# A change to a kernel

A Trainium2 kernel in raw Bass. Each change is traced through the code before it is run; then its result is given, and at the end why.

## The inputs

From the reference program:

~~~python
kernel_name = 'mk_adaln_ffn_d1_seqx_r2_9873a9'
~~~

The reference program's inputs, by name, type and shape:

~~~text
x: float32 [8, 512, 2048]
itok_B_3_7: int32 [8]
L0_cond_A: float32 [8, 2048, 16]
L0_cond_B: float32 [8, 16, 2048]
L0_ffn_weight: float32 [2048, 2048]
L0_ffn_bias: float32 [2048]
L0_ffn_gate_w: float32 [8, 2048]
L0_ffn_in_channel_scale: float32 [8, 2048]
L0_ffn_out_channel_scale: float32 [8, 2048]
~~~

## The kernel

This version passes the check below.

~~~python
from contextlib import ExitStack
import concourse.bass as bass
from concourse import mybir
P = 128
F32 = mybir.dt.float32
F16 = mybir.dt.float16
BF16 = mybir.dt.bfloat16
I32 = mybir.dt.int32
FP8 = mybir.dt.float8e4
ALU = mybir.AluOpType
ACT = mybir.ActivationFunctionType
AX = mybir.AxisListType
def adaln_ffn(nc, x, ids, lora_a, lora_b, weight, bias, gate_w, ics, ocs, out):
    NB, S, H = x.shape
    NA, O, R = lora_a.shape
    E = gate_w.shape[0]
    C = H // P
    T = S // P
    QW = 512
    Q = O // QW
    CQ = C // Q
    RE = R * E
    BW = R + E
    CT = 32
    PARTS = 3
    K2 = PARTS * PARTS * E
    UN = Q * T
    WT = O // P
    HALF = C // 2
    OSB = 4
    NPRE = 3
    XTB = 4
    assert CQ * CT == P and BW <= CT and XTB == CQ
    assert RE == P and NA * R == P and H == O and Q * CQ == C and CQ == T == 4 and NB == 8
    x_v = x.rearrange("b (t p) h -> b p t h", p=P)
    out_v = out.rearrange("b (t p) h -> b p t h", p=P)
    a_v = lora_a.rearrange("a (p c) r -> p a (c r)", c=C)
    w_v = weight.rearrange("(w p) h -> w p h", p=P)
    gate_v = gate_w.rearrange("e (p c) -> p e c", c=C)
    ics_v = ics.rearrange("e (p c) -> p e c", c=C)
    with ExitStack() as ctx:
        def sb(name, shape, dt):
            return ctx.enter_context(nc.sbuf_tensor(name, shape, dt))
        def ps(name, shape, dt):
            return ctx.enter_context(nc.psum_tensor(name, shape, dt))
        def sem(name):
            return ctx.enter_context(nc.semaphore(name))
        wt = sb("sign_w_T", [P, C // 2, O], F16)
        wt8 = wt[:].bitcast(FP8).rearrange("p c (o b) -> p c b o", b=2)
        xb = sb("x_rows", [P, 2, T, H], F32)
        bc = sb("bx_weights", [P, C, NA, R], F32)
        bcur = sb("bx_logit_weights_now", [P, 2, C, CT], F32)
        acol = sb("a_cols", [P, NA, C, R], F32)
        icss = sb("in_scale_scaled", [P, E, C], F32)
        icsb = sb("in_scale_entry", [P, E * C], F32)
        gate = sb("gate_cols", [P, E, C], F32)
        g = sb("g_parts", [P, 2, 2, C, RE], F16)
        gtmp = sb("g_full", [P, 2, CQ, RE], F32)
        m = sb("m_rows", [P, O], F32)
        xT = sb("x_T", [P, XTB, T, P], F32)
        biasb = sb("bias_rows", [P, O], F32)
        oparts = sb("out_scale_stack", [K2, O], BF16)
        pT = sb("p_T", [P, 2, T, P], F32)
        rT = sb("r_T", [K2, 2, T, P], BF16)
        scaled = sb("scaled", [P, OSB, QW], F32)
        sgn = scaled[:].rearrange("p n q -> p (n q)")[:, 0:H // 2].bitcast(FP8).rearrange("p (n h) -> p n h", n=2)
        sgnw = scaled[:].rearrange("p n q -> p (n q)")[:, 0:H // 2].bitcast(F16).rearrange("p (n h) -> p n h", n=2)
        brows = m
        achunks = bc[:].rearrange("p c a w -> p (c a w)")[:, 0:C * P].rearrange("p (c n) -> p c n", c=C)
        ident = sb("ident", [P, P], F32)
        ident16 = sb("ident16", [P, P], F16)
        identb = sb("identb", [P, P], BF16)
        rw = sb("b_to_logits", [P, NA, E], F32)
        ga = sb("gate_a", [P, E], F32)
        diag = sb("adapter_diag", [P, NA], F32)
        absmax = sb("absmax", [P, NA + 1], F32)
        rowmax = sb("rowmax", [NA + 1, 2], F32)
        pow2 = sb("pow2", [P, NA + 1], F32)
        upscale = sb("upscale", [P, NA + 1], F32)
        unscale = sb("unscale", [P, NA], F32)
        unow = sb("unscale_now", [P, 2], F32)
        idrow = sb("id_row", [1, NB], I32)
        number = sb("number", [1, NB], I32)
        numberf = sb("number_f", [1, NB], F32)
        idf = sb("id_f", [1, NB], F32)
        key = sb("key", [1, NB], F32)
        pairs = sb("pairs", [1, 3, NB, NB], F32)
        rank = sb("rank", [1, NB], F32)
        sortedf = sb("sorted_f", [1, 2, NB], F32)
        order = sb("order", [1, NB], I32)
        adapter = sb("adapter", [1, NB], I32)
        isnew = sb("is_new", [1, NB], I32)
        mx = sb("logit_max", [P, T], F32)
        sm = sb("exp_sum", [P, T], F32)
        rs = sb("exp_sum_inv", [P, T], F32)
        rt = sb("routing", [P, T, E], F32)
        rparts = sb("routing_parts", [P, T, PARTS, PARTS, E], BF16)
        pn = sb("p_rows", [P, T, R, E], F32)
        ofull = pT[:, 0, 0, :]
        op16 = [pT[:, 0, 1 + i, 0:P // 2].bitcast(BF16) for i in range(PARTS)]
        accs = pn[:].rearrange("p t r e -> p (t r e)")
        fold = sb("tile_fold", [P, BW], F32)
        folds = sb("tile_folds", [P, NA, BW], F32)
        foldnow = sb("tile_fold_now", [P, 2, BW], F32)
        spread = sb("rank_spread", [P, CT], F32)
        psM = ps("ps_m", [P, QW], F32)
        psT = ps("ps_x_T", [P, 2, QW], F32)
        psPre = ps("ps_pre", [P, NPRE, QW], F32)
        psOs = ps("ps_oscale", [P, QW], F32)
        psP = ps("ps_p_T", [P, T, P], F32)
        psA = psP[:].rearrange("p t n -> p (t n)")
        psM2 = [psM[:], psPre[:, NPRE - 1]]
        psB = [*psM2, psT[:, 0], psT[:, 1]]
        acc = psA[:, 0:T * BW].rearrange("p (t w) -> p t w", t=T)
        spare = [psA[:, T * BW + i * T * E:T * BW + (i + 1) * T * E].rearrange("p (t e) -> p t e", t=T) for i in range(3)]
        ex, rtp, rd = spare
        psR = psT[:, 0, 0:QW // 2].bitcast(BF16).rearrange("p (t n) -> p t n", t=T)
        psMax = psPre[:, 1, 0:P]
        psR0 = psOs[:, 0:QW // 2].bitcast(BF16).rearrange("p (t n) -> p t n", t=T)
        psW = [psPre[:, 0].bitcast(F16).rearrange("p (c n) -> p c n", c=HALF),
               psOs[:].bitcast(F16).rearrange("p (c n) -> p c n", c=HALF)]
        ids_in = sem("ids_in")
        number_ok = sem("number_ok")
        sort_step = sem("sort_step")
        order_ok = sem("order_ok")
        gate_in = sem("gate_in")
        ics_in = sem("ics_in")
        bias_in = sem("bias_in")
        ocs_in = sem("ocs_in")
        a_in = sem("a_in")
        b_in = sem("b_in")
        w_in = [sem(f"w_in{i}") for i in range(4)]
        x_in = [[sem(f"x_in{i}_{q}") for q in range(Q)] for i in range(2)]
        stored = [[sem(f"stored{i}_{q}") for q in range(Q)] for i in range(2)]
        osplit = sem("osplit")
        ostack_in = sem("ostack_in")
        ident_ok = sem("ident_ok")
        opart_ok = sem("opart_ok")
        max_ok = sem("max_ok")
        amax_done = sem("amax_done")
        rowpow_ok = sem("rowpow_ok")
        powmm_done = sem("powmm_done")
        achunks_ok = sem("achunks_ok")
        bcur_zero = sem("bcur_zero")
        fold_ok = sem("fold_ok")
        gcols_ok = sem("gcols_ok")
        gtiles_done = sem("gtiles_done")
        gtiles_ok = sem("gtiles_ok")
        ga_done = sem("ga_done")
        prep = sem("prep")
        rw_ok = sem("rw_ok")
        scale_ok = sem("scale_ok")
        ics_scaled = sem("ics_scaled")
        icsb_ok = sem("icsb_ok")
        gfold_done = sem("gfold_done")
        spread_ok = sem("spread_ok")
        btr_done = sem("btr_done")
        bt_ok = sem("bt_ok")
        folds_ok = sem("folds_ok")
        sign_ok = sem("sign_ok")
        wtr_done = sem("wtr_done")
        wt_ok = sem("wt_ok")
        bcur_ok = sem("bcur_ok")
        gfull_ok = sem("gfull_ok")
        ghigh_ok = sem("ghigh_ok")
        glow_ok = sem("glow_ok")
        xtr_done = sem("xtr_done")
        xT_ok = sem("xT_ok")
        bx_done = sem("bx_done")
        acc_ok = sem("acc_ok")
        fold_done = sem("fold_done")
        m_done = sem("m_done")
        m_ok = sem("m_ok")
        chain = sem("chain")
        exp_in = sem("exp_in")
        exp_ok = sem("exp_ok")
        rp_ok = sem("rp_ok")
        pr_done = sem("pr_done")
        pT_ok = sem("pT_ok")
        rT_ok = sem("rT_ok")
        pre_done = sem("pre_done")
        os_done = sem("os_done")
        oscale_ok = sem("oscale_ok")
        mul_done = sem("mul_done")
        xbias_ok = sem("xbias_ok")
        out_ok = sem("out_ok")
        pool_out_ok = sem("pool_out_ok")
        block = ctx.enter_context(nc.Block())
        FIRST = {1: 5, 2: 7, 3: 8, 4: 10, 5: 11, 6: 12, 7: 14, 11: 16, 12: 17, 13: 18, 14: 19}
        SECOND = {0: 4, 1: 6, 3: 9, 6: 13, 7: 15}
        assert sorted([*FIRST.values(), *SECOND.values()]) == list(range(CQ, C + CQ))
        GROUP = {1: 0, 3: 1, 6: 2, 8: 3}
        FOLD = 8
        TAKE = FOLD + 1
        PTR = UN - 1
        GSLOT = {8: 0, 9: 1, 12: 2, 14: 3}
        SOFT = {FOLD: ([], ["max"]), FOLD + 1: (["shift"], []), FOLD + 2: (["sum"], ["inverse", "routing"]),
                FOLD + 3: (["rows", "part 0"], ["rest 0", "part 1"]), FOLD + 4: (["rest 1", "part 2"], [])}
        SOFTMAX_OPS = [op for s in sorted(SOFT) for ops in SOFT[s] for op in ops]
        X_LOAD = {3: 0, 5: 1, 8: 2, 11: 3}
        EVAC = {4: [0, 1], 5: [2, 3], 6: [4, 5], **{w: [w - 1] for w in range(7, WT)}}
        SPLIT = {1: 0, 2: 1, 3: 2, 4: 3, **{8 + n: Q + n for n in range(Q)}}
        M_PARTS = {12: [8, 9], 13: [10], 14: [11], 15: []}
        POOL_T = 2
        def bank(k, s):
            return k.at(UN, s) % NPRE
        M_CHUNKS = {1: range(0, 5), 2: range(5, 10), 3: range(10, C)}
        def dve_tiles(s):
            return sum(i % T != POOL_T for i in range(s + 1))
        def unit(table, s, ahead, ahead2):
            u = table.get(s)
            return None if u is None or not (ahead if u < C else ahead2) else u
        class Step:
            def __init__(self, k):
                self.k, self.par = k, k % 2
            def at(self, per, c):
                return per * self.k + c
            def half(self, per, c):
                return self.k // 2 * per + c
        def entries(body):
            for k in range(NB):
                body(Step(k), k < NB - 1, k < NB - 2)
        @block.sync
        def _(sp):
            def entry(dram, k):
                at = order[0:1, k:k + 1] if isinstance(k, int) else order[0:1, bass.ds(k, 1)]
                b = sp.value_load(at, min_val=0, max_val=NB - 1)
                return dram[bass.ds(b, 1)].rearrange("b p t h -> (b p) t h")
            def load_x(src, par, q):
                sp.dma_start(xb[:, par, :, q * QW:(q + 1) * QW],
                             src[:, :, q * QW:(q + 1) * QW]).then_inc(x_in[par][q], 16)
            sp.dma_start(idrow[:], ids.rearrange("(a b) -> a b", a=1)).then_inc(ids_in, 16)
            sp.dma_start(icss[:], ics_v).then_inc(ics_in, 16)
            sp.dma_start(acol[:].rearrange("p a c r -> p a (c r)"), a_v).then_inc(a_in, 16)
            sp.dma_start(gate[:], gate_v).then_inc(gate_in, 16)
            for w in range(WT):
                if w == 1:
                    sp.dma_start(brows[:], lora_b.rearrange("a r i -> (a r) i")).then_inc(b_in, 16)
                if w == 3:
                    sp.wait_ge(order_ok, 3)
                    first = entry(x_v, 0)
                if w in X_LOAD:
                    load_x(first, 0, X_LOAD[w])
                if w == 4:
                    sp.dma_start(ofull, ocs.rearrange("e (j n) -> (e j) n", n=P)).then_inc(ocs_in, 16)
                if w >= 4:
                    sp.wait_ge(sign_ok, w - 3)
                sp.dma_start(xb[:, 1, w % 4, :], w_v[w]).then_inc(w_in[w % 4], 16)
            sp.dma_start(biasb[:], bias.rearrange("(a o) -> a o", a=1).broadcast_to([P, O])).then_inc(bias_in, 16)
            sp.wait_ge(opart_ok, 3)
            for i in range(PARTS):
                for jj in range(PARTS):
                    row = (i * PARTS + jj) * E
                    sp.dma_start(oparts[row:row + E, :].rearrange("e (j n) -> e j n", n=P),
                                 op16[jj]).then_inc(ostack_in, 16)
            sp.wait_ge(sign_ok, WT)
            second = entry(x_v, 1)
            for q in range(Q):
                load_x(second, 1, q)
            def last_block(k, here, q):
                for t in range(T):
                    if q == Q - 1 or t == T - 1:
                        sp.wait_ge(out_ok, k.at(UN, OSB + dve_tiles(T * q + t)))
                        if t >= POOL_T:
                            sp.wait_ge(pool_out_ok, q + 1)
                    if q == Q - 1:
                        sp.dma_start(here[:, t:t + 1, q * QW:(q + 1) * QW],
                                     xb[:, k.par, t:t + 1, q * QW:(q + 1) * QW]).then_inc(stored[k.par][q], 16)
                if q < Q - 1:
                    sp.dma_start(here[:, :, q * QW:(q + 1) * QW],
                                 xb[:, k.par, :, q * QW:(q + 1) * QW]).then_inc(stored[k.par][q], 16)
            def body(k, ahead, ahead2):
                here = entry(out_v, k.at(1, 0))
                after = entry(x_v, k.at(1, 2)) if ahead2 else None
                for q in range(Q):
                    if not ahead:
                        last_block(k, here, q)
                        continue
                    sp.wait_ge(out_ok, k.at(UN, OSB + T * (q + 1)))
                    sp.dma_start(here[:, :, q * QW:(q + 1) * QW],
                                 xb[:, k.par, :, q * QW:(q + 1) * QW]).then_inc(stored[k.par][q], 16)
                    if ahead2:
                        sp.wait_ge(stored[k.par][q], k.half(16, 16))
                        load_x(after, k.par, q)
            entries(body)
            for par in range(2):
                for q in range(Q):
                    split = par == 1 and q == Q - 1
                    sp.wait_ge(stored[par][q], 16 * (NB // 2 + (T - 1 if split else 0)))
        @block.gpsimd
        def _(pool):
            nc.gpsimd.memset(ident[:], 0.0).then_inc(ident_ok, 1)
            pool.wait_ge(ident_ok, 1)
            nc.gpsimd.affine_select(out=ident[:], in_=ident[:], compare_op=ALU.not_equal, fill=1.0, base=0,
                                    pattern=[[-1, P]], channel_multiplier=1).then_inc(ident_ok, 1)
            pool.wait_ge(ident_ok, 2)
            nc.gpsimd.tensor_copy(ident16[:], ident[:]).then_inc(ident_ok, 1)
            nc.gpsimd.tensor_copy(identb[:], ident[:]).then_inc(ident_ok, 1)
            nc.gpsimd.iota(number[:], pattern=[[1, NB]], base=0, channel_multiplier=0).then_inc(number_ok, 1)
            nc.gpsimd.memset(bcur[:], 0.0).then_inc(bcur_zero, 1)
            for jj in range(CQ):
                sl = slice(jj * CT, jj * CT + BW)
                if jj == 0:
                    nc.gpsimd.tensor_copy(fold[:], ident[:, sl]).then_inc(fold_ok, 1)
                else:
                    pool.wait_ge(fold_ok, jj)
                    nc.gpsimd.tensor_tensor(fold[:], fold[:], ident[:, sl], ALU.add).then_inc(fold_ok, 1)
            pool.wait_ge(fold_ok, CQ)
            nc.gpsimd.tensor_copy(folds[:, :, 0:R], fold[:, 0:R].unsqueeze(1).broadcast_to([P, NA, R])).then_inc(fold_ok, 1)
            pool.wait_ge(gate_in, 16)
            pool.wait_ge(bcur_zero, 1)
            nc.gpsimd.tensor_copy(bcur[:, 0, :, 0:E], gate[:].rearrange("p e c -> p c e")).then_inc(gcols_ok, 1)
            pool.wait_ge(scale_ok, 1)
            nc.gpsimd.tensor_tensor(icss[:], icss[:], upscale[:, NA:NA + 1].unsqueeze(2).broadcast_to([P, E, C]),
                                    ALU.mult).then_inc(ics_scaled, 1)
            pool.wait_ge(ics_scaled, 1)
            def adapter_of(k):
                at = adapter[0:1, k:k + 1] if isinstance(k, int) else adapter[0:1, bass.ds(k, 1)]
                return pool.value_load(at, min_val=0, max_val=NA - 1)
            def scale_for(a, count, before):
                if before is not None:
                    pool.wait_ge(gfull_ok, before)
                nc.gpsimd.tensor_tensor(icsb[:], icss[:].rearrange("p e c -> p (e c)"),
                                        upscale[:, bass.ds(a, 1)].broadcast_to([P, E * C]), ALU.mult).then_inc(icsb_ok, 1)
                pool.wait_ge(icsb_ok, count)
            def g_full(a, grp):
                cols = acol[:, bass.ds(a, 1)].rearrange("p a c r -> p (a c) r")[:, grp * CQ:(grp + 1) * CQ, :]
                nc.gpsimd.tensor_tensor(gtmp[:, grp % 2].rearrange("p c (r e) -> p c r e", e=E),
                                        cols.unsqueeze(3).broadcast_to([P, CQ, R, E]),
                                        icsb[:].rearrange("p (e c) -> p c e", e=E)[:, grp * CQ:(grp + 1) * CQ]
                                        .unsqueeze(2).broadcast_to([P, CQ, R, E]), ALU.mult).then_inc(gfull_ok, 1)
            def take_weights(a, par):
                nc.gpsimd.tensor_copy(foldnow[:, par], folds[:, bass.ds(a, 1)].rearrange("p a w -> p (a w)")).then_inc(bcur_ok, 1)
                nc.gpsimd.tensor_copy(bcur[:, par, :, 0:R],
                                      bc[:, :, bass.ds(a, 1), :].rearrange("p c a w -> p c (a w)")).then_inc(bcur_ok, 1)
                nc.gpsimd.tensor_copy(unow[:, par:par + 1], unscale[:, bass.ds(a, 1)]).then_inc(bcur_ok, 1)
            pool.wait_ge(order_ok, 3)
            a01 = [adapter_of(0), adapter_of(1)]
            for b in range(2):
                for grp in range(Q):
                    if grp == 0:
                        scale_for(a01[b], b + 1, Q * b if b else None)
                    if 4 * b + grp >= 2:
                        pool.wait_ge(glow_ok, 4 * b + grp - 1)
                    g_full(a01[b], grp)
                    if 4 * b + grp == 3:
                        pool.wait_ge(folds_ok, 1)
                        pool.wait_ge(fold_ok, CQ + 1)
                        take_weights(a01[0], 0)
                        take_weights(a01[1], 1)
            def add_bias(par, q):
                for t in range(T):
                    xs = xb[:, par, t, q * QW:(q + 1) * QW]
                    nc.gpsimd.tensor_tensor(xs, xs, biasb[:, q * QW:(q + 1) * QW], ALU.add).then_inc(xbias_ok, 1)
            pool.wait_ge(bias_in, 16)
            for q in range(Q):
                pool.wait_ge(xtr_done, CQ * (q + 1))
                add_bias(0, q)
            def body(k, ahead, ahead2):
                if ahead2:
                    a = adapter_of(k.at(1, 2))
                def next_g(grp):
                    if not ahead2:
                        return
                    if grp == 0:
                        pool.wait_ge(glow_ok, 2 * Q)
                        scale_for(a, k.at(1, 3), k.at(Q, 2 * Q))
                    g_full(a, grp)
                def next_low(grp):
                    if not ahead2:
                        return
                    sl = slice(grp * CQ, (grp + 1) * CQ)
                    pool.wait_ge(ghigh_ok, k.at(Q, 2 * Q + grp + 1))
                    nc.gpsimd.tensor_tensor(g[:, k.par, 1, sl, :], gtmp[:, grp % 2], g[:, k.par, 0, sl, :],
                                            ALU.subtract).then_inc(glow_ok, 1)
                    if grp + 2 < Q:
                        pool.wait_ge(glow_ok, k.at(Q, 2 * Q + grp + 1))
                def next_bias(q):
                    if not ahead:
                        return
                    pool.wait_ge(xtr_done, k.at(C, C + CQ * (q + 1)))
                    add_bias(1 - k.par, q)
                next_g(0)
                next_g(1)
                next_bias(0)
                next_bias(1)
                next_bias(2)
                next_low(0)
                next_g(2)
                next_low(1)
                next_g(3)
                if ahead2:
                    pool.wait_ge(oscale_ok, k.at(UN, 2))
                    take_weights(a, k.par)
                next_low(2)
                next_low(3)
                next_bias(3)
                if not ahead:
                    pool.wait_ge(xbias_ok, k.at(UN, UN))
                    for q in range(Q):
                        s = T * q + POOL_T
                        pool.wait_ge(mul_done, k.at(UN, s + OSB + 1))
                        xs = xb[:, k.par, POOL_T, q * QW:(q + 1) * QW]
                        nc.gpsimd.tensor_tensor(xs, xs, scaled[:, s % OSB], ALU.add).then_inc(pool_out_ok, 1)
            entries(body)
        @block.scalar
        def _(act):
            def g_high(par, grp):
                nc.scalar.activation(g[:, par, 0, grp * CQ:(grp + 1) * CQ, :], gtmp[:, grp % 2], ACT.Copy).then_inc(ghigh_ok, 1)
            def evac_x(u, tr, free):
                act.wait_ge(xtr_done, tr)
                if free is not None:
                    act.wait_ge(bx_done, free)
                nc.scalar.activation(xT[:, u % XTB], psT[:, u % 2, :].rearrange("p (t n) -> p t n", t=T), ACT.Copy).then_inc(xT_ok, 1)
            def evac_m(par, q, src=psM[:]):
                return nc.scalar.activation(m[:, q * QW:(q + 1) * QW], src, ACT.Copy, scale=unow[:, par:par + 1])
            def exps(count):
                act.wait_ge(exp_in, count)
                nc.scalar.activation(ex[:], ex[:], ACT.Exp).then_inc(exp_ok, 1)
            def evac_acc(count):
                act.wait_ge(bx_done, count)
                nc.scalar.activation(accs, psA, ACT.Copy).then_inc(acc_ok, 1)
            def evac_pr(par, count, psR=psR):
                act.wait_ge(pr_done, count)
                nc.scalar.activation(pT[:, par], psP[:], ACT.Copy).then_inc(pT_ok, 1)
                nc.scalar.activation(rT[:, par], psR[0:K2], ACT.Copy).then_inc(rT_ok, 1)
            for w in range(WT):
                act.wait_ge(w_in[w % 4], 16 * (w // 4 + 1))
                if w >= 2:
                    act.wait_ge(wtr_done, w - 1)
                nc.scalar.activation(sgn[:, w % 2, :], xb[:, 1, w % 4, :], ACT.Sign, saturate=False).then_inc(sign_ok, 1)
                for u in EVAC.get(w, []):
                    evac_x(u, u + 1, u // CQ if u >= XTB else None)
                if w in SPLIT:
                    n = SPLIT[w]
                    act.wait_ge(gfull_ok, n + 1)
                    g_high(n // Q, n % Q)
                if w >= 8 and w % 4 == 0:
                    if w == 8:
                        act.wait_ge(btr_done, Q)
                        act.wait_ge(bcur_ok, 6)
                    q = w // 4 - 2
                    act.wait_ge(m_done, q + 1)
                    evac_m(0, q, psM2[q % 2]).then_inc(m_ok, 1)
            evac_x(C - 1, C, Q - 1)
            evac_acc(Q)
            act.wait_ge(m_done, Q - 1)
            evac_m(0, Q - 2, psM2[(Q - 2) % 2]).then_inc(m_ok, 1)
            exps(1)
            evac_x(C, C + 1, Q)
            evac_x(C + 1, C + 2, Q)
            act.wait_ge(m_done, Q)
            evac_m(0, Q - 1, psM2[(Q - 1) % 2]).then_inc(m_ok, 1)
            nc.scalar.activation(scaled[0:1, 0, 0:1], ident[0:1, 0:1], ACT.Copy).then_inc(oscale_ok, 1)
            act.wait_ge(ostack_in, 16 * K2 // E)
            evac_pr(0, 1, psR0)
            for u in (C + 2, C + 3):
                evac_x(u, u + 1, Q)
            def body(k, ahead, ahead2):
                if ahead:
                    k1 = k.at(1, 1)
                    at = isnew[0:1, k1:k1 + 1] if isinstance(k1, int) else isnew[0:1, bass.ds(k1, 1)]
                    new = act.value_load(at, min_val=0, max_val=1)
                for s in range(UN):
                    q, t = divmod(s, T)
                    if ahead and s == FOLD:
                        evac_acc(k.at(Q, 2 * Q))
                    if ahead and s == FOLD + 2:
                        exps(k.at(1, 2))
                    u = unit(FIRST, s, ahead, ahead2)
                    if u is not None:
                        evac_x(u, k.at(C, C + u + 1), k.at(Q, Q + u // CQ))
                    if ahead and s == PTR:
                        evac_pr(1 - k.par, k.at(1, 2))
                    if ahead and q >= 1 and t == 0:
                        with act.If(new == 1):
                            act.wait_ge(os_done, k.at(UN, s + 1))
                            evac_m(1 - k.par, q - 1)
                    act.wait_ge(os_done, k.at(UN, s + 1))
                    if not ahead and s >= OSB and t == POOL_T:
                        act.wait_ge(pool_out_ok, q)
                    else:
                        act.wait_ge(mul_done, k.at(UN, s + 1))
                    nc.scalar.activation(scaled[:, s % OSB, :], psOs[:], ACT.Copy).then_inc(oscale_ok, 1)
                    u = unit(SECOND, s, ahead, ahead2)
                    if u is not None:
                        evac_x(u, k.at(C, C + u + 1), k.at(Q, Q + u // CQ))
                    if ahead2 and s - 1 in GSLOT:
                        grp = GSLOT[s - 1]
                        act.wait_ge(gfull_ok, k.at(Q, 2 * Q + grp + 1))
                        g_high(k.par, grp)
                    if ahead and s == UN - 1:
                        with act.If(new == 1):
                            act.wait_ge(pre_done, k.at(UN, s + 1))
                            evac_m(1 - k.par, Q - 1)
            act.wait_ge(order_ok, 3)
            entries(body)
        @block.vector
        def _(dve):
            V = nc.vector
            def sort_entries():
                steps_done = [0]
                def link(i):
                    steps_done[0] += 1
                    i.then_inc(sort_step, 1)
                    dve.wait_ge(sort_step, steps_done[0])
                def along(a):
                    return a.unsqueeze(1).broadcast_to([1, NB, NB])
                def across(a):
                    return a.unsqueeze(2).broadcast_to([1, NB, NB])
                dve.wait_ge(number_ok, 1)
                dve.wait_ge(ids_in, 16)
                V.tensor_copy(idf[:], idrow[:])
                link(V.tensor_copy(numberf[:], number[:]))
                link(V.scalar_tensor_tensor(out=key[:], in0=idf[:], scalar=float(NB), in1=numberf[:],
                                            op0=ALU.mult, op1=ALU.add))
                link(V.tensor_tensor(pairs[:, 0], along(key[:]), across(key[:]), ALU.is_lt))
                link(V.tensor_reduce(rank[:], pairs[:, 0], AX.X, ALU.add))
                link(V.tensor_tensor(pairs[:, 0], along(rank[:]), across(numberf[:]), ALU.is_equal))
                V.tensor_tensor(pairs[:, 1], pairs[:, 0], along(numberf[:]), ALU.mult)
                link(V.tensor_tensor(pairs[:, 2], pairs[:, 0], along(idf[:]), ALU.mult))
                link(V.tensor_reduce(sortedf[:], pairs[:, 1:3], AX.X, ALU.add))
                V.tensor_copy(order[:], sortedf[:, 0]).then_inc(order_ok, 1)
                V.tensor_copy(adapter[:], sortedf[:, 1]).then_inc(order_ok, 1)
                V.tensor_tensor(isnew[:, 1:NB], sortedf[:, 1, 1:NB], sortedf[:, 1, 0:NB - 1],
                                ALU.not_equal).then_inc(order_ok, 1)
            def split_oscale():
                dve.wait_ge(ocs_in, 16)
                V.tensor_copy(op16[0], ofull).then_inc(opart_ok, 1)
                dve.wait_ge(opart_ok, 1)
                V.tensor_tensor(ofull, ofull, op16[0], ALU.subtract).then_inc(osplit, 1)
                dve.wait_ge(osplit, 1)
                V.tensor_copy(op16[1], ofull).then_inc(opart_ok, 1)
                dve.wait_ge(opart_ok, 2)
                V.tensor_tensor(op16[2], ofull, op16[1], ALU.subtract).then_inc(opart_ok, 1)
            def evac_w(w):
                dve.wait_ge(wtr_done, w + 1)
                V.tensor_copy(wt[:, :, w * P:(w + 1) * P], psW[w % 2]).then_inc(wt_ok, 1)
            def g_low(par, grp, count):
                dve.wait_ge(ghigh_ok, count)
                sl = slice(grp * CQ, (grp + 1) * CQ)
                V.tensor_tensor(g[:, par, 1, sl, :], gtmp[:, grp % 2], g[:, par, 0, sl, :], ALU.subtract).then_inc(glow_ok, 1)
            sort_entries()
            dve.wait_ge(ics_in, 16)
            V.tensor_reduce(absmax[:, NA:NA + 1], icss[:].rearrange("p e c -> p (e c)"), AX.X, ALU.max,
                            apply_absolute_value=True).then_inc(max_ok, 1)
            dve.wait_ge(a_in, 16)
            V.tensor_reduce(absmax[:, 0:NA], acol[:].rearrange("p a c r -> p a (c r)"), AX.X, ALU.max,
                            apply_absolute_value=True).then_inc(max_ok, 1)
            V.tensor_copy(achunks.rearrange("p c (a r) -> p a c r", a=NA), acol[:]).then_inc(achunks_ok, 1)
            dve.wait_ge(ident_ok, 4)
            V.memset(spread[:, R:CT], 0.0).then_inc(spread_ok, 1)
            V.tensor_reduce(spread[:, 0:R], ident[:].rearrange("p (a r) -> p r a", r=R), AX.X, ALU.add).then_inc(spread_ok, 1)
            V.tensor_reduce(diag[:], ident[:].rearrange("p (a r) -> p a r", r=R), AX.X, ALU.add).then_inc(prep, 1)
            dve.wait_ge(amax_done, 1)
            V.tensor_reduce(rowmax[:, 0:1], psMax[0:NA + 1, :], AX.X, ALU.max).then_inc(prep, 1)
            dve.wait_ge(prep, 2)
            V.tensor_scalar(rowmax[:, 0:1], rowmax[:, 0:1], 2.0 ** -100, None, ALU.max).then_inc(prep, 1)
            dve.wait_ge(prep, 3)
            V.tensor_scalar(rowmax[:, 1:2].bitcast(I32), rowmax[:, 0:1].bitcast(I32), 0x7F800000, None,
                            ALU.bitwise_and).then_inc(rowpow_ok, 1)
            dve.wait_ge(powmm_done, 1)
            V.tensor_copy(pow2[:], psMax[:, 0:NA + 1]).then_inc(prep, 1)
            dve.wait_ge(prep, 4)
            V.reciprocal(upscale[:], pow2[:]).then_inc(prep, 1)
            V.tensor_scalar(unscale[:], pow2[:, 0:NA], pow2[:, NA:NA + 1], 2.0 ** -13, ALU.mult, ALU.mult).then_inc(prep, 1)
            dve.wait_ge(prep, 5)
            V.tensor_scalar(upscale[:, 0:NA], upscale[:, 0:NA], 2.0 ** 7, None, ALU.mult).then_inc(prep, 1)
            V.tensor_scalar(upscale[:, NA:NA + 1], upscale[:, NA:NA + 1], 2.0 ** 6, None, ALU.mult).then_inc(scale_ok, 1)
            evac_w(0)
            dve.wait_ge(gtiles_done, 1)
            V.tensor_copy(accs[:, 0:P], psA[:, 0:P]).then_inc(gtiles_ok, 1)
            def evac_bt(n):
                dve.wait_ge(btr_done, n + 1)
                V.tensor_copy(bc[:, n * CQ:(n + 1) * CQ, :, :],
                              psB[n].rearrange("p (c a r) -> p c a r", c=CQ, a=NA)).then_inc(bt_ok, 1)
            evac_bt(0)
            evac_bt(1)
            dve.wait_ge(ga_done, 1)
            V.tensor_copy(ga[:], psP[:, 0, 0:E]).then_inc(prep, 1)
            dve.wait_ge(prep, 8)
            V.tensor_tensor(rw[:], ga[:].unsqueeze(1).broadcast_to([P, NA, E]),
                            diag[:].unsqueeze(2).broadcast_to([P, NA, E]), ALU.mult).then_inc(rw_ok, 1)
            evac_bt(2)
            evac_bt(3)
            evac_w(1)
            dve.wait_ge(gfold_done, 1)
            V.tensor_copy(folds[:, :, R:BW], psA[:, 0:NA * E].rearrange("p (a e) -> p a e", a=NA)).then_inc(folds_ok, 1)
            g_low(0, 0, 1)
            evac_w(2)
            g_low(0, 1, 2)
            CH = 9
            def softmax(b, op):
                def after(c):
                    dve.wait_ge(chain, b(CH, c))
                logits, bx = acc[:, :, R:BW], acc[:, :, 0:R]
                def parts(i, src):
                    return V.tensor_copy(rparts[:, :, i], src[:].unsqueeze(2).broadcast_to([P, T, PARTS, E]))
                if op == "max":
                    dve.wait_ge(fold_done, b(1, 1))
                    V.tensor_reduce(mx[:], logits, AX.X, ALU.max).then_inc(chain, 1)
                if op == "shift":
                    after(1)
                    V.tensor_tensor(ex[:], logits, mx[:].unsqueeze(2).broadcast_to([P, T, E]),
                                    ALU.subtract).then_inc(exp_in, 1)
                if op == "sum":
                    dve.wait_ge(exp_ok, b(1, 1))
                    V.tensor_reduce(sm[:], ex[:], AX.X, ALU.add).then_inc(chain, 1)
                if op == "inverse":
                    after(2)
                    V.reciprocal(rs[:], sm[:]).then_inc(chain, 1)
                if op == "routing":
                    after(3)
                    V.tensor_tensor(rt[:], ex[:], rs[:].unsqueeze(2).broadcast_to([P, T, E]), ALU.mult).then_inc(chain, 1)
                    V.tensor_tensor(rtp[:], ex[:], rs[:].unsqueeze(2).broadcast_to([P, T, E]), ALU.mult).then_inc(chain, 1)
                if op == "rows":
                    after(4)
                    V.tensor_tensor(pn[:], bx.unsqueeze(3).broadcast_to([P, T, R, E]),
                                    rt[:].unsqueeze(2).broadcast_to([P, T, R, E]), ALU.mult).then_inc(rp_ok, 1)
                if op == "part 0":
                    after(5)
                    parts(0, rtp).then_inc(chain, 1)
                if op == "rest 0":
                    after(6)
                    V.tensor_tensor(rd[:], rtp[:], rparts[:, :, 0, 0, :], ALU.subtract).then_inc(chain, 1)
                if op == "part 1":
                    after(7)
                    parts(1, rd).then_inc(chain, 1)
                if op == "rest 1":
                    after(8)
                    V.tensor_tensor(rd[:], rd[:], rparts[:, :, 1, 0, :], ALU.subtract).then_inc(chain, 1)
                if op == "part 2":
                    after(9)
                    parts(2, rd).then_inc(rp_ok, 1)
            for w in range(3, WT):
                evac_w(w)
                if w == 6:
                    split_oscale()
                if w in SPLIT:
                    n = SPLIT[w]
                    g_low(n // Q, n % Q, n + 1)
            fixed = lambda per, c: c
            for op in SOFTMAX_OPS:
                softmax(fixed, op)
            def body(k, ahead, ahead2):
                nxt = lambda per, c: k.at(per, per + c)
                def add_tile(s):
                    q, t = divmod(s, T)
                    if not ahead and t == POOL_T:
                        return
                    dve.wait_ge(mul_done, k.at(UN, s + OSB + 1))
                    dve.wait_ge(xbias_ok, k.at(UN, s + 1))
                    xs = xb[:, k.par, t, q * QW:(q + 1) * QW]
                    V.tensor_tensor(xs, psPre[:, bank(k, s)], xs, ALU.add).then_inc(out_ok, 1)
                for s in range(UN):
                    q, t = divmod(s, T)
                    first, second = SOFT.get(s, ([], [])) if ahead else ([], [])
                    dve.wait_ge(pre_done, k.at(UN, s + 1))
                    dve.wait_ge(oscale_ok, k.at(UN, s + 2))
                    pre, by = psPre[:, bank(k, s)], scaled[:, s % OSB]
                    to = by if not ahead and t == POOL_T else pre
                    V.tensor_tensor(to, pre, by, ALU.mult).then_inc(mul_done, 1)
                    for op in first:
                        softmax(nxt, op)
                    add_tile(s)
                    for op in second:
                        softmax(nxt, op)
            V.memset(mx[:, 0:1], 0.0).then_inc(out_ok, OSB)
            V.memset(mx[:, 1:2], 0.0).then_inc(mul_done, OSB)
            entries(body)
        @block.tensor
        def _(pe):
            mm = nc.tensor.matmul
            def transpose_x(u, par, loaded, free):
                if loaded is not None:
                    pe.wait_ge(x_in[par][u // CQ], loaded)
                if free is not None:
                    pe.wait_ge(xT_ok, free)
                for t in range(T):
                    i = nc.tensor.transpose(psT[:, u % 2, t * P:(t + 1) * P], xb[:, par, t, u * P:(u + 1) * P],
                                            ident[:])
                i.then_inc(xtr_done, 1)
            def product_x(grp, par, ready):
                pe.wait_ge(xT_ok, ready)
                for jj in range(CQ):
                    i = mm(psA[jj * CT:(jj + 1) * CT, :], bcur[:, par, grp * CQ + jj, :],
                           xT[:, jj].rearrange("p t n -> p (t n)"), start=(grp == 0), stop=(grp == Q - 1))
                i.then_inc(bx_done, 1)
            def fold_tiles(ready, par):
                pe.wait_ge(acc_ok, ready)
                for t in range(T):
                    i = mm(acc[:, t, :], accs[:, t * P:(t + 1) * P], foldnow[:, par], start=True, stop=True)
                i.then_inc(fold_done, 1)
            def product_m(q, chunks, par, to=psM[:]):
                for c in chunks:
                    for part in range(2):
                        i = mm(to, g[:, par, part, c, :], wt8[:, c // 2, c % 2, q * QW:(q + 1) * QW],
                               start=(c == 0 and part == 0), stop=(c == C - 1 and part == 1))
                return i
            def transpose_pr(ready, free, psR=psR):
                pe.wait_ge(rp_ok, ready)
                if free is not None:
                    pe.wait_ge(xT_ok, free)
                for t in range(T):
                    nc.tensor.transpose(psP[:, t, :], pn[:, t].rearrange("p r e -> p (r e)"), ident[:])
                for t in range(T):
                    i = nc.tensor.transpose(psR[0:K2, t, :], rparts[:, t].rearrange("p i j e -> p (i j e)"), identb[:])
                i.then_inc(pr_done, 1)
            def transpose_w(w):
                pe.wait_ge(sign_ok, w + 1)
                if w >= 2:
                    pe.wait_ge(wt_ok, w - 1)
                for c in range(HALF):
                    i = nc.tensor.transpose(psW[w % 2][:, c, :], sgnw[:, w % 2, c:H // 2:HALF], ident16[:])
                i.then_inc(wtr_done, 1)
            pe.wait_ge(ident_ok, 4)
            pe.wait_ge(max_ok, 2)
            mm(psMax[0:NA + 1, :], absmax[:], ident[:], start=True, stop=True).then_inc(amax_done, 1)
            pe.wait_ge(rowpow_ok, 1)
            mm(psMax[:, 0:NA + 1], rowmax[:, 1:2].broadcast_to([NA + 1, P]), ident[0:NA + 1, 0:NA + 1],
               start=True, stop=True).then_inc(powmm_done, 1)
            pe.wait_ge(gcols_ok, 1)
            pe.wait_ge(achunks_ok, 1)
            for c in range(C):
                jj = c % CQ
                i = mm(psA[jj * CT:(jj + 1) * CT, 0:P], bcur[:, 0, c, :], achunks[:, c, :], start=(c < CQ), stop=(c >= C - CQ))
            i.then_inc(gtiles_done, 1)
            transpose_w(0)
            pe.wait_ge(b_in, 16)
            for c in range(C):
                i = nc.tensor.transpose(psB[c // CQ][:, (c % CQ) * P:(c % CQ + 1) * P], brows[:, c * P:(c + 1) * P],
                                        ident[:])
                if c % CQ == CQ - 1:
                    i.then_inc(btr_done, 1)
            pe.wait_ge(gtiles_ok, 1)
            pe.wait_ge(fold_ok, CQ)
            mm(psA[:, 0:E], accs[:, 0:P], fold[:, 0:E], start=True, stop=True).then_inc(ga_done, 1)
            transpose_w(1)
            pe.wait_ge(rw_ok, 1)
            pe.wait_ge(spread_ok, 2)
            for jj in range(CQ):
                i = mm(psA[jj * CT:(jj + 1) * CT, 0:NA * E], spread[:], rw[:].rearrange("p a e -> p (a e)"),
                       start=True, stop=True)
            i.then_inc(gfold_done, 1)
            transpose_w(2)
            transpose_w(3)
            transpose_x(0, 0, 16, None)
            transpose_x(1, 0, None, None)
            def transpose_x0(u):
                transpose_x(u, 0, 16 if u % CQ == 0 else None, u - 1)
            def transpose_x1(u):
                transpose_x(u, 1, 16 if u == 0 else None, C + u - 1)
            for w in range(4, WT + 4):
                if 7 <= w < WT:
                    transpose_x0(w)
                if w < WT:
                    transpose_w(w)
                for n in M_PARTS.get(w, [w - 4]):
                    q, t = divmod(n, T)
                    if t == 0:
                        pe.wait_ge(wt_ok, T * (q + 1))
                        if q == 0:
                            pe.wait_ge(bt_ok, 2)
                    if q == 0:
                        pe.wait_ge(glow_ok, t + 1)
                    if t == 0 and q >= 2:
                        pe.wait_ge(m_ok, q - 1)
                    i = product_m(q, range(t * CQ, (t + 1) * CQ), 0, psM2[q % 2])
                    if t == T - 1:
                        i.then_inc(m_done, 1)
                if w == 5:
                    pe.wait_ge(bcur_ok, 3)
                    product_x(0, 0, CQ)
                if w in (2 * CQ, 3 * CQ, C - 1):
                    grp = Q - 1 if w == C - 1 else w // CQ - 1
                    product_x(grp, 0, CQ * (grp + 1))
                for u in {4: [2, 3], 5: [4, 5], 6: [6]}.get(w, []):
                    transpose_x0(u)
                if w == WT + 2:
                    transpose_x1(0)
                    transpose_x1(1)
                if w == WT:
                    fold_tiles(1, 0)
            transpose_pr(2, None, psR0)
            transpose_x1(2)
            transpose_x1(3)
            pe.wait_ge(m_ok, Q)
            pe.wait_ge(order_ok, 3)
            pe.wait_ge(ostack_in, 16 * K2 // E)
            def body(k, ahead, ahead2):
                def wait_pre(s):
                    u = s - NPRE
                    if ahead or u < 0:
                        pe.wait_ge(out_ok, k.at(UN, OSB + u + 1))
                    elif u % T == POOL_T:
                        pe.wait_ge(mul_done, k.at(UN, OSB + u + 1))
                    else:
                        pe.wait_ge(out_ok, k.at(UN, OSB + dve_tiles(u)))
                def slots(new):
                    for s in range(UN):
                        q, t = divmod(s, T)
                        sl = slice(q * QW, (q + 1) * QW)
                        def transpose(table):
                            u = unit(table, s, ahead, ahead2)
                            if u is None:
                                return
                            if u < C:
                                loaded = k.half(16, 16 + 16 * k.par) if u % CQ == 0 else None
                                transpose_x(u, 1 - k.par, loaded, k.at(C, C + u - 1))
                            else:
                                loaded = k.half(16, 32) if u == C else None
                                transpose_x(u - C, k.par, loaded, k.at(C, C + u - 1))
                        if ahead and s in GROUP:
                            if GROUP[s] == 0:
                                pe.wait_ge(bcur_ok, k.at(3, 6))
                            product_x(GROUP[s], 1 - k.par, k.at(C, C + CQ * (GROUP[s] + 1)))
                        transpose(FIRST)
                        if ahead and s == PTR:
                            transpose_pr(k.at(2, 4), k.at(C, 2 * C + CQ - 1) if ahead2 else None)
                        if ahead and s == UN - 1:
                            with pe.If(new == 1):
                                product_m(q, M_CHUNKS[t], 1 - k.par)
                        if s == 0:
                            pe.wait_ge(pT_ok, k.at(1, 1))
                            pe.wait_ge(rT_ok, k.at(1, 1))
                        pe.wait_ge(oscale_ok, k.at(UN, s + 1))
                        mm(psOs[:], rT[:, k.par, t, :], oparts[:, sl], start=True, stop=True).then_inc(os_done, 1)
                        wait_pre(s)
                        mm(psPre[:, bank(k, s)], pT[:, k.par, t, :], m[:, sl], start=True, stop=True).then_inc(pre_done, 1)
                        transpose(SECOND)
                        if ahead and t >= 1 and s < UN - 1:
                            if s == 1:
                                pe.wait_ge(glow_ok, k.at(Q, 2 * Q))
                            with pe.If(new == 1):
                                product_m(q, M_CHUNKS[t], 1 - k.par)
                        if ahead and s == FOLD:
                            fold_tiles(k.at(1, 2), 1 - k.par)
                if ahead:
                    k1 = k.at(1, 1)
                    at = isnew[0:1, k1:k1 + 1] if isinstance(k1, int) else isnew[0:1, bass.ds(k1, 1)]
                    new = pe.value_load(at, min_val=0, max_val=1)
                    slots(new)
                else:
                    slots(None)
            entries(body)
_INS = ['x', 'itok_B_3_7', 'L0_cond_A', 'L0_cond_B', 'L0_ffn_weight', 'L0_ffn_bias', 'L0_ffn_gate_w',
        'L0_ffn_in_channel_scale', 'L0_ffn_out_channel_scale']
def kernel(**inputs):
    import numpy as _np
    import concourse.bacc as _bacc
    from concourse import mybir as _mybir
    from concourse.bass_utils import run_bass_kernel_spmd as _run
    nc = _bacc.Bacc("TRN2", target_bir_lowering=False, num_devices=1, dynamic_dma_scratch_size=1024)
    arrays, args = {}, []
    for name in _INS:
        a = _np.ascontiguousarray(inputs[name])
        arrays[f"in_{name}_dram"] = a
        args.append(nc.dram_tensor(f"in_{name}_dram", a.shape, _mybir.dt.from_np(a.dtype), kind="ExternalInput").ap())
    shape = inputs['x'].shape
    args.append(nc.dram_tensor("out_0_dram", shape, _mybir.dt.float32, kind="ExternalOutput").ap())
    adaln_ffn(nc, *args)
    r = _run(nc, [arrays], core_ids=[0])
    return r.results[0]["out_0_dram"]
~~~

## The check

Each version is built for the chip and then run in the instruction-level simulator with its race detector on. The run must end, and the outputs must be finite and agree with the reference within bounds. A version can fail by a data race, a semaphore race, a deadlock, NaN or inf, wrong values, a read of memory that it has not written, or a refusal by the build. The simulator fills memory that was never written with NaN and refuses most reads of bytes that still belong to an earlier tile.

## Change 1, to the kernel above

~~~diff
--- before.py
+++ after.py
@@ -28,7 +28,8 @@
     WT = O // P
     HALF = C // 2
     OSB = 4
-    NPRE = 3
+    NPRE = 2
+    NOS = 2
     XTB = 4
     assert CQ * CT == P and BW <= CT and XTB == CQ
     assert RE == P and NA * R == P and H == O and Q * CQ == C and CQ == T == 4 and NB == 8
@@ -106,7 +107,7 @@
         psM = ps("ps_m", [P, QW], F32)
         psT = ps("ps_x_T", [P, 2, QW], F32)
         psPre = ps("ps_pre", [P, NPRE, QW], F32)
-        psOs = ps("ps_oscale", [P, QW], F32)
+        psOs = ps("ps_oscale", [P, NOS, QW], F32)
         psP = ps("ps_p_T", [P, T, P], F32)
         psA = psP[:].rearrange("p t n -> p (t n)")
         psM2 = [psM[:], psPre[:, NPRE - 1]]
@@ -115,10 +116,10 @@
         spare = [psA[:, T * BW + i * T * E:T * BW + (i + 1) * T * E].rearrange("p (t e) -> p t e", t=T) for i in range(3)]
         ex, rtp, rd = spare
         psR = psT[:, 0, 0:QW // 2].bitcast(BF16).rearrange("p (t n) -> p t n", t=T)
-        psMax = psPre[:, 1, 0:P]
-        psR0 = psOs[:, 0:QW // 2].bitcast(BF16).rearrange("p (t n) -> p t n", t=T)
+        psMax = psOs[:, 1, 0:P]
+        psR0 = psOs[:, 0, 0:QW // 2].bitcast(BF16).rearrange("p (t n) -> p t n", t=T)
         psW = [psPre[:, 0].bitcast(F16).rearrange("p (c n) -> p c n", c=HALF),
-               psOs[:].bitcast(F16).rearrange("p (c n) -> p c n", c=HALF)]
+               psOs[:, 0].bitcast(F16).rearrange("p (c n) -> p c n", c=HALF)]
         ids_in = sem("ids_in")
         number_ok = sem("number_ok")
         sort_step = sem("sort_step")
@@ -481,7 +482,7 @@
                         act.wait_ge(pool_out_ok, q)
                     else:
                         act.wait_ge(mul_done, k.at(UN, s + 1))
-                    nc.scalar.activation(scaled[:, s % OSB, :], psOs[:], ACT.Copy).then_inc(oscale_ok, 1)
+                    nc.scalar.activation(scaled[:, s % OSB, :], psOs[:, k.at(UN, s) % NOS], ACT.Copy).then_inc(oscale_ok, 1)
                     u = unit(SECOND, s, ahead, ahead2)
                     if u is not None:
                         evac_x(u, k.at(C, C + u + 1), k.at(Q, Q + u // CQ))
@@ -823,8 +824,9 @@
                         if s == 0:
                             pe.wait_ge(pT_ok, k.at(1, 1))
                             pe.wait_ge(rT_ok, k.at(1, 1))
-                        pe.wait_ge(oscale_ok, k.at(UN, s + 1))
-                        mm(psOs[:], rT[:, k.par, t, :], oparts[:, sl], start=True, stop=True).then_inc(os_done, 1)
+                        if k.at(UN, s) >= NOS:
+                            pe.wait_ge(oscale_ok, k.at(UN, s))
+                        mm(psOs[:, k.at(UN, s) % NOS], rT[:, k.par, t, :], oparts[:, sl], start=True, stop=True).then_inc(os_done, 1)
                         wait_pre(s)
                         mm(psPre[:, bank(k, s)], pT[:, k.par, t, :], m[:, sl], start=True, stop=True).then_inc(pre_done, 1)
                         transpose(SECOND)
~~~

### Trace

1. The hunks in order.
 - Constants: `NPRE` 3 to 2, new `NOS = 2`.
 - `psOs` grows from one bank to `[P, NOS, QW]`. `psPre` shrinks to two banks, so `psM2[1]` and `psB[1]`, both `psPre[:, NPRE - 1]`, become psPre bank 1.
 - `psMax` moves to psOs bank 1. `psR0` and `psW[1]` sit in psOs bank 0.
 - ScalarE's evacuation reads `psOs[:, k.at(UN, s) % NOS]`.
 - TensorE's wait goes from `oscale_ok >= k.at(UN, s + 1)` to `>= k.at(UN, s)`, skipped for the first two slots. The matmul target alternates.

2. Space and legality. Before: psM 1, psT 2, psPre 3, psOs 1, psP 1, in all 8 banks. Now: 1 + 2 + 2 + 2 + 1 = 8. Each `psOs[:, i]` is [128, 512] fp32, 2048 bytes, so one matmul output fits one bank. `Step.k` is a Python int, so the index is static. The F16 view of bank 0 has 1024 elements, split as 8 by 128, as before. The build has nothing new to refuse here.

3. Do the moved startup views collide? psMax is written twice by TensorE and read by VectorE; `amax_done`, `rowpow_ok` and `powmm_done` order these. `transpose_w(1)` writes psOs bank 0, a different bank. The main loop first writes psOs bank 1 at global slot 1. VectorE's pow2 copy increments `prep`, which VectorE waits for before `evac_w(0)` and all later `wt_ok` increments. TensorE has waited for `wt_ok` 16 by then, so that read is ordered.

4. psPre bank 1 at startup: the B transposes for n = 1 go there and `evac_bt(1)` reads them. `product_m(1, ...)` writes the bank after TensorE's `pe.wait_ge(bt_ok, 2)`. The q = 3 product waits for `m_ok` 2, and the loop begins after `pe.wait_ge(m_ok, Q)`, hence after its last ScalarE read. Slot 1 of entry 0 may write it. Closed by that wait.

5. Main-loop psPre with two banks. `wait_pre` uses u = s - 2. Entry 0, slot 0 asks `out_ok >= 3` and slot 1 asks 4, both met by the initial `OSB` increment. Slot 2 asks 5, which is tile 0 finished. Entry 3, slot 0 asks 48 + 4 - 2 + 1 = 51, tile 46 finished, the last user of the same bank. In the last entry, slot 4 has u = 2 and waits for the multiply, which is the only psPre read for a Pool tile; slot 15 has u = 13 and waits for `dve_tiles(13)`. The ring holds.

6. psOs reuse itself. `oscale_ok` starts with one increment, so after evacuation of global slot n it is n + 2. Slot s waits for s, meaning slot s - 2 was evacuated. Slot 2 waits for 2, slot 63 for 63. The two-bank ring is exact. Slots 0 and 1 have no such wait, but slot 0 has `pe.wait_ge(rT_ok, ...)` for 1, behind ScalarE's psR0 read. That closes bank 0; step 3 closed bank 1.

7. What else did the old, stronger wait order? ScalarE's slot body runs `evac_m(1 - k.par, q - 1)`, which reads psM, when `ahead and q >= 1 and t == 0`, before that slot's scaled copy with its `oscale_ok` increment. This evac_m increments nothing of its own. TensorE starts overwriting psM with `product_m(q, M_CHUNKS[t], 1 - k.par)` at t = 1, chunk 0 with `start` true. Which wait stands between them?

8. Entry 0, q = 1, if entry 1 has a new adapter. ScalarE at slot 4 waits for `os_done` 5, reads psM for quarter 0, then makes the scaled copy, lifting `oscale_ok` to 6. TensorE at slot 5 formerly waited for 6, so the psM read had finished. Now it waits for 5, given by slot 3's copy. It can run both slot-5 matmuls and begin `product_m(1, range(0, 5), ...)` with the slot-4 psM read not started or still running.

9. Could another wait at slot 5 cover it? `wait_pre(5)` asks `out_ok >= 8`, tile 3; VectorE's tile 3 needs only `oscale_ok >= 5`. FIRST[5] is unit 11, with `xT_ok >= 16 + 10`, covering unit 9, evacuated at ScalarE slot 3. Unit 10 is evacuated at slot 4 before evac_m and would not cover it either. GROUP and SECOND have no slot 5. Nothing covers it.

10. Slot 9, q = 2: FIRST, SECOND and GROUP have no entry 9. The wait is `oscale_ok >= 9`, slot 7. `fold_tiles` at the end of slot 8 waits for `acc_ok`, incremented before ScalarE's slot-8 evac_m. `out_ok` reaches only tile 7. Unordered again. Slot 13: FIRST unit 18 needs `xT_ok` for unit 16, evacuated at slot 11, while the psM read is at slot 12. Unordered too.

11. Does q = 0 suffer as well? The previous entry's last evac_m follows the scaled copy of slot 15. At slot 1, SECOND unit 6 waits for unit 4's xT copy, which ScalarE makes in slot 0 of this entry, after that evac_m. For entries with `ahead` this closes slot 1, so the gap is only q = 1, 2, 3.

12. Is m itself safe? evac_m writes quarter q - 1 after `os_done` of slot 4q. The Trainium skill's TensorE page states that matmuls complete in program order, so the psPre matmul of slot 4q - 1 that read m is done. Readers in the next entry come many slots later, behind higher `oscale_ok` values.

13. Does the branch run? It needs `isnew == 1` for some entry 1 to 7: two different sorted ids among eight drawn ones. The draw is not printed, but with NA = 8 adapters it is very likely. Both engines load the same flag, and the branches themselves add no ordering between engines.

14. Deadlock: the changed wait is weaker, and psPre's u = s - 2 needs only tiles whose matmuls and copies were issued two slots earlier. No cycle appears.

15. Weighing: the weakened wait removes the only edge from ScalarE's psM read at slots 4, 8, 12 to TensorE's overwrite at slots 5, 9, 13. The Trainium skill's PSUM page says a TensorE write and a ScalarE read of one bank and quadrant must be kept apart. Wrong m values could follow on some schedules, but the missing order exists on every schedule where the branch is taken. The forecast is a data race on psM, met first.

Verdict before the run: it fails with a data race (chance of passing: 4 in 100).

### Result

The version failed with a data race.

~~~text
PsumBankConflict: PSUM bank conflict (core 0): Activation READ(ps_m) and the earlier PE WRITE(ps_m) both use PSUM bank 0, partitions 0-31, and nothing orders them: the earlier instruction is PE instruction #621 and engine Activation is only synchronized with PE instructions through #604.
Prior Instruction I-4654 :  PE Matmult out=[dt.float32@ps_m_set:[[512, 128], [1, 512]]] in=[dt.float8e4@sign_w_T_set+9216:[[32768, 128], [2, 512]], dt.float16@g_parts_set+2560:[[8192, 128], [1, 128]]] start_tensor_calc=False stop_tensor_calc=False tile_size=(128, 128) tile_position=(0, 0) 
Current Instruction I-1744 : ACT Activation wait:S[os_done]>=21 out=[dt.float32@m_rows_set:[[2048, 128], [1, 512]]] in=[dt.float32@ps_m_set:[[512, 128], [1, 512]], 0, dt.float32@unscale_now_set:[[2, 128], [1, 1]], 0] func=ActivationFunctionType.Copy 
~~~

## Trying a fix

Steps 7 and 8 found this. The ScalarE read waiting for `os_done` 21 is entry 1, slot 4; offsets 2560 and 9216 mark the `product_m` write as quarter 1, chunk 4, low part, in slot 5. Before `product_m`, TensorE needs the previous slot's scaled copy.

~~~diff
--- before.py
+++ after.py
@@ -832,4 +832,6 @@
                         transpose(SECOND)
                         if ahead and t >= 1 and s < UN - 1:
+                            if t == 1:
+                                pe.wait_ge(oscale_ok, k.at(UN, s + 1))
                             if s == 1:
                                 pe.wait_ge(glow_ok, k.at(Q, 2 * Q))
~~~

At slots 5, 9 and 13 the new wait asks for 6, 10 and 14 within the entry, which the scaled copies of slots 4, 8 and 12 supply after `evac_m` in ScalarE order. Slot 1 gets the same guard. TensorE has issued both matmuls of its slot by then, so the awaited copy depends on nothing later and no cycle arises. Both two-bank rings stay. The remaining risk is a later fault the first one hid. Chance of passing: 93 in 100.

The patched version passed the check.

The run confirms that the added wait closes the psM race and that no second fault stood behind it in the simulator; the patched version was not run on a chip. The patch cures the fault and keeps both two-bank rings. At slot 1 the wait is redundant, since step 11 already closes that slot. It also stands outside `with pe.If(new == 1):`, so it orders slots whose product is skipped; moving it inside would avoid that.

## Why change 1 failed

The deciding rule is on the skill's PSUM page: TensorE's write and ScalarE's read of one bank and quadrant must be ordered. Before the change, the psOs wait did this as a side effect: the copy that it counted came after `evac_m` in ScalarE's order. The same order is missing on a chip (not run): the read could collide, or return the next quarter's partial sums.

The trace in hindsight. The forecast was right, and steps 7 and 8 decided it. Step 8 worked the race out at entry 0, while the message shows the same slots one entry later. Recounted, step 9's `xT_ok` 26 and `out_ok` 8 and step 10's waits for slots 9 and 13 hold. Step 13 left open whether the branch runs; the message settles that it was taken in entry 1. The races of step 10 are not shown by the run, and the patched version's wait covers them too.

To carry over. When a semaphore wait is relaxed, for instance because its own buffer gained a bank, list every earlier instruction on the signalling engine that it also ordered, especially those that increment nothing, such as `evac_m` here, and check that each one that still needs that order gets it from another wait.
